# A change to a kernel

A Trainium2 kernel in Tile for eight cores. Each change is traced through the code before it is run; then its result is given, and at the end why.

## The inputs

From the reference program:

~~~python
kernel_name = 'mk_xattn_ffn_d1_seqx_r4_7cc1a6'
~~~

The reference program's inputs, by name, type and shape, before any split over the cores:

~~~text
x: bfloat16 [4, 1024, 256]
ctx_1024: bfloat16 [4, 77, 256]
L0_xattn_w_q: bfloat16 [256, 256]
L0_xattn_b_q: bfloat16 [256]
L0_xattn_w_kv: bfloat16 [512, 256]
L0_xattn_b_kv: bfloat16 [512]
L0_xattn_w_out: bfloat16 [256, 256]
L0_xattn_b_out: bfloat16 [256]
L0_ffn_wg: bfloat16 [256, 8]
L0_ffn_fc1_w: bfloat16 [8, 1024, 256]
L0_ffn_fc1_b: bfloat16 [8, 1024]
L0_ffn_fc2_w: bfloat16 [8, 1024, 256]
L0_ffn_fc2_b: bfloat16 [8, 256]
L0_ffn_ln_gamma: bfloat16 [256]
L0_ffn_ln_beta: bfloat16 [256]
~~~

## The kernel

This version passes the check below.

~~~python
import contextlib
import numpy as np
import ml_dtypes
import concourse.bass as bass
import concourse.tile as tile
from concourse import mybir
from concourse.libnrt import PhysicalAddress, get_dma_mask_from_physical, logical_to_physical_core_id
F32 = mybir.dt.float32
BF16 = mybir.dt.bfloat16
F16 = mybir.dt.float16
I32 = mybir.dt.int32
U32 = mybir.dt.uint32
AX = mybir.AxisListType
OP = mybir.AluOpType
ACTF = mybir.ActivationFunctionType
ET = mybir.EngineType
P = 128
D = 256
T = 4
NTOK = 512
NH = 16
HD = 16
NK = 77
E = 8
HF = 1024
HC = 8
CAP = 1280.0
NSLOT = 1024
EPS_LN = 1e-5
EPS_GATE = 1.1920929e-07
GROUP = [list(range(8))]
def input_shard_spec():
    return {
        "x": (("core_a", "core_b"), "hbm", None),
        "ctx_1024": (("core_a", "core_b"), None, None),
        "L0_ffn_fc1_w": (("core_a", "core_b", "hbm"), None, None),
    }
NG = 3
GH = [6, 6, 4]
GW = 512
CH = [(g, j, min(P, GH[g] * NK - j * P), 6 * g + ([0, 1, 3, 4] if g < 2 else [0, 1, 1])[j])
      for g in range(NG) for j in range(4 if g < 2 else 3)]
NC = len(CH)
def _const(nc, name, arr, dt):
    np_dt = {BF16: ml_dtypes.bfloat16, F32: np.float32, F16: np.float16}[dt]
    return nc.inline_tensor(np.ascontiguousarray(arr).astype(np_dt), name=name)
def kernel(tc, ins, outs):
    with contextlib.ExitStack() as st:
        _kernel(tc, ins, outs, st)
def _kernel(tc, ins, outs, st):
    nc = tc.nc
    x, ctx = ins["x"], ins["ctx_1024"]
    out = outs[0]
    def nosync(a, b):
        tc.add_manual_dep(a.ins, b.ins.name, mybir.DependencyInfo(mybir.DependencyClass.NoSync, mybir.DependencyReason.DATA), reason="order")
    def sync(a, b):
        tc.add_manual_dep(a.ins, b.ins.name, mybir.DependencyInfo(mybir.DependencyClass.Sync, mybir.DependencyReason.DATA), reason="order")
    ar = np.arange(P)
    blk = (ar[:, None] // HD == np.arange(6)[None, :]).astype(np.float32)
    up = (ar[:, None] < ar[None, :]).astype(np.float32)
    lo = (ar[:, None] > ar[None, :]).astype(np.float32)
    vm = np.zeros((P, NC, 3), np.float32)
    for n, (gi, j, r, h0) in enumerate(CH):
        for q in range(r):
            vm[q, n, 6 * gi + (j * P + q) // NK - h0] = 1.0
    vm2 = vm.reshape(P, -1)
    bfc = np.concatenate([np.eye(P), blk, up, lo, np.ones((P, P)), vm2], axis=1)
    c_bf = _const(nc, "c_bf", bfc, BF16)
    NBF = bfc.shape[1]
    selst = np.zeros((32, NG, GW), np.float32)
    for gi in range(NG):
        for q in range(GH[gi] * NK):
            selst[q // NK, gi, q] = -1.0
    c_sel = _const(nc, "c_sel", selst, BF16)
    c_io = _const(nc, "c_io", np.broadcast_to(np.arange(1, NSLOT + 1)[None, :], (P, NSLOT)), F16)
    scanpat = np.tile(np.array([0, 1, 1, 1.0]), 16)
    f32c = np.concatenate([np.broadcast_to(np.concatenate([np.arange(8), np.ones(32), scanpat])[None, :], (P, 104)),
                           np.arange(8)[None, :] * P + ar[:, None]], axis=1)
    c_f32 = _const(nc, "c_f32", f32c, F32)
    pref = (np.arange(8)[None, :] < np.arange(8)[:, None]).astype(np.float32)
    c_pref = _const(nc, "c_pref", pref, F32)
    cp = st.enter_context(tc.sbuf_pool(name="cp", bufs=1))
    wp = st.enter_context(tc.sbuf_pool(name="wp", bufs=1))
    sp = st.enter_context(tc.sbuf_pool(name="sp", bufs=1))
    front = contextlib.ExitStack()
    psa = front.enter_context(tc.psum_pool(name="psa", bufs=2))
    def pt_(tag, shape, dt=F32, name="t"):
        return psa.tile(shape, dt, tag=tag, name=name, bufs={"pa": 2, "pp": 3, "po": 1, "pt": 2}[tag])
    st.enter_context(tc.manual_schedule(engines={ET.PE, ET.Activation, ET.DVE, ET.Pool}))
    x_sb = sp.tile([P, T, D], BF16, name="x_sb")
    xv = x[0].rearrange("(p t) d -> p t d", t=T)
    idt = cp.tile([P, P + 6], BF16, name="idt")
    ident, blkm = idt[:, 0:P], idt[:, P:P + 6]
    nc.sync.dma_start(out=x_sb[:, 0:2], in_=xv[:, 0:2])
    nc.scalar.dma_start(out=x_sb[:, 2:4], in_=xv[:, 2:4])
    nc.scalar.dma_start(out=idt[:], in_=c_bf[:, 0:P + 6])
    ctx_sb = sp.tile([NK, D], BF16, name="ctx_sb")
    nc.scalar.dma_start(out=ctx_sb[:], in_=ctx[0])
    wkv_n = wp.tile([P, 4, D], BF16, name="wkv_n")
    nc.sync.dma_start(out=wkv_n[:], in_=ins["L0_xattn_w_kv"].rearrange("(c p) i -> p c i", p=P))
    wq_n = wp.tile([P, 2, D], BF16, name="wq_n")
    nc.sync.dma_start(out=wq_n[:], in_=ins["L0_xattn_w_q"].rearrange("(c p) i -> p c i", p=P))
    w1_n = wp.tile([P, HC, D], BF16, name="w1_n", tag="w1y")
    nc.sync.dma_start(out=w1_n[:], in_=ins["L0_ffn_fc1_w"][0].rearrange("(p c) d -> p c d", c=HC))
    kc = cp.tile([P, NBF - P - 6], BF16, name="kc")
    nc.sync.dma_start(out=kc[:], in_=c_bf[:, P + 6:])
    upm, lom, ones = (kc[:, i * P:(i + 1) * P] for i in range(3))
    vmask = kc[:, 3 * P:].rearrange("p (j h) -> p j h", h=3)
    wo_n = wp.tile([P, 2, D], BF16, name="wo_n")
    nc.sync.dma_start(out=wo_n[:], in_=ins["L0_xattn_w_out"].rearrange("(c p) i -> p c i", p=P))
    zero = cp.tile([P, 512], BF16, name="zero")
    nc.vector.memset(zero[:], 0.0)
    eps = cp.tile([P, 1], F32, name="eps")
    nc.vector.memset(eps[:], EPS_LN)
    brow = cp.tile([3, D], BF16, name="brow")
    bkv = ins["L0_xattn_b_kv"].rearrange("(h two d) -> two h d", two=2, d=HD)
    nc.gpsimd.dma_start(out=brow[0:1, :], in_=ins["L0_xattn_b_q"][None, :])
    nc.gpsimd.dma_start(out=brow[1:2, :].rearrange("p (h d) -> p h d", d=HD), in_=bkv[0][None])
    nc.gpsimd.dma_start(out=brow[2:3, :], in_=ins["L0_xattn_b_out"][None, :])
    pads = cp.tile([P, 2, D], BF16, name="pads")
    kbd = sp.tile([P, NG, GW], BF16, name="kbd")
    for gi in range(NG):
        nc.vector.memset(kbd[0:96, gi, GH[gi] * NK:], 0.0)
    nc.vector.memset(kbd[64:96, 2, :], 0.0)
    mpads = [sp.tile([P, NG, P], BF16, name="mpad%d" % i) for i in range(2)]
    qT = sp.tile([P, NG, NTOK], BF16, name="qT")
    nc.vector.memset(qT[64:96, 2], 0.0)
    nc.vector.memset(qT[96:128], 0.0)
    wqT = wp.tile([P, 2, 320], BF16, name="wqT")
    nc.gpsimd.memset(pads[:], 0.0)
    nc.gpsimd.memset(wqT[:, :, 256:], 0.0)
    wg_sb = cp.tile([P, 2, E], BF16, name="wg_sb")
    nc.gpsimd.dma_start(out=wg_sb[:], in_=ins["L0_ffn_wg"].rearrange("(c p) e -> p c e", p=P))
    nc.gpsimd.dma_start(out=pads[0:1, 0, :].rearrange("p (h d) -> p h d", d=HD), in_=bkv[1][None])
    nc.gpsimd.dma_start(out=pads[0:1, 1, :], in_=ins["L0_xattn_b_out"][None, :])
    for i in range(2):
        nc.gpsimd.memset(mpads[i][:], 0.0)
    nc.sync.dma_start(out=kbd[96:128], in_=c_sel[:, :, :])
    fcol = cp.tile([P, f32c.shape[1]], F32, name="fcol")
    nc.sync.dma_start(out=fcol[:], in_=c_f32[:, :])
    iota_e, ones32, scanp, slotidx = fcol[:, 0:8], fcol[:, 8:40], fcol[:, 40:104], fcol[:, 104:112]
    iota = cp.tile([P, NSLOT], F16, name="iota")
    nc.sync.dma_start(out=iota[:], in_=c_io[:, :])
    b1_bf = cp.tile([P, E, HC], BF16, name="b1_bf")
    rows = cp.tile([8, D], BF16, name="rows")
    prow = cp.tile([1, 8], F32, name="prow")
    ga_bc = cp.tile([P, D], BF16, name="ga_bc")
    be_bc = cp.tile([P, D], BF16, name="be_bc")
    w2 = wp.tile([P, E, HC, D], BF16, name="w2")
    w2_loads = [nc.sync.dma_start(out=w2[:, e], in_=ins["L0_ffn_fc2_w"][e].rearrange("(p c) d -> p c d", c=HC)) for e in range(E)]
    act_set = nc.scalar.preload_act_table_set("natural_log_exp_and_others")
    def warm(n):
        z = pt_("pa", [P, 512], name="warm")
        for _ in range(n):
            nc.tensor.matmul(z[:], zero[:, 0:P], zero[:], start=True, stop=True)
    st1 = sp.tile([P, T, 6], F32, name="st1")
    mv1 = sp.tile([P, T, 2], F32, name="mv1")
    rs1 = sp.tile([P, T], F32, name="rs1")
    nb1 = sp.tile([P, T], F32, name="nb1")
    xh1 = sp.tile([P, T, D], BF16, name="xh1")
    xh1T = sp.tile([P, 2, T, P], BF16, name="xh1T")
    wkvT = wp.tile([P, 2, 2 * D], BF16, name="wkvT")
    woT = wp.tile([P, 2, 2, P], BF16, name="woT")
    ctxT = sp.tile([P, 2, 9, NK], BF16, name="ctxT")
    xT = sp.tile([P, 2, T, P], BF16, name="xT")
    bcol = cp.tile([P, 16], F32, name="bcol")
    bqk = cp.tile([P, NG, 3], F32, name="bqk")
    bob = cp.tile([P, 2], BF16, name="bob")
    warm(8)
    for h in range(2):
        for t in (2 * h, 2 * h + 1):
            nc.vector.bn_stats(st1[:, t, :], x_sb[:, t, :])
        for t in (2 * h, 2 * h + 1):
            nc.vector.bn_aggr(mv1[:, t, :], st1[:, t, :])
        ts = slice(2 * h, 2 * h + 2)
        nc.scalar.activation(rs1[:, ts], mv1[:, ts, 1], ACTF.Ln, bias=eps[:])
        nc.scalar.activation(rs1[:, ts], rs1[:, ts], ACTF.Exp, scale=-0.5)
    def norm1(t):
        nc.vector.tensor_scalar(xh1[:, t, :], x_sb[:, t, :], mv1[:, t, 0:1], rs1[:, t:t + 1], OP.subtract, OP.mult)
    def x1T(h):
        xp = pt_("pa", [P, 2, 2, P], BF16, name="xTp")
        for c in range(2):
            for t in range(2):
                nc.tensor.transpose(xp[:, c, t, :], xh1[:, 2 * h + t, c * P:(c + 1) * P], ident)
        return xp
    cTp = pt_("pp", [P, 2, P], BF16, name="cTp")
    for c in range(2):
        nc.tensor.transpose(cTp[:, c, 0:NK], ctx_sb[:, c * P:(c + 1) * P], ident[0:NK, 0:NK])
    norm1(0)
    norm1(1)
    nc.vector.tensor_copy(ctxT[:, :, 0, :], cTp[:, :, 0:NK])
    wkvp = pt_("pt", [P, 2, 4, P], BF16, name="wkvp")
    for ci in range(2):
        for co in range(4):
            nc.tensor.transpose(wkvp[:, ci, co, :], wkv_n[:, co, ci * P:(ci + 1) * P], ident)
    wkvs = wkvp[:].rearrange("p i a o -> p i (a o)").rearrange("p i (h two d) -> p two i h d", two=2, d=HD)
    wkvd = wkvT[:].rearrange("p i (two h d) -> p two i h d", two=2, d=HD)
    nc.scalar.copy(wkvd[:, 0], wkvs[:, 0])
    norm1(2)
    norm1(3)
    wqp = pt_("pp", [P, 2, 2, P], BF16, name="wqp")
    for ci in range(2):
        for co in range(2):
            nc.tensor.transpose(wqp[:, ci, co, :], wq_n[:, co, ci * P:(ci + 1) * P], ident)
    xp0 = x1T(0)
    nc.scalar.copy(wqT[:, :, 0:256], wqp[:].rearrange("p i a o -> p i (a o)"))
    pb = pt_("pt", [P, 20], BF16, name="pb")
    for gi in range(NG):
        w = 16 * GH[gi]
        nc.tensor.transpose(pb[0:w, 4 * gi:4 * gi + 3], brow[:, 96 * gi:96 * gi + w], ident[0:3, 0:3])
    for c in range(2):
        nc.tensor.transpose(pb[:, 12 + 4 * c:15 + 4 * c], brow[:, c * P:(c + 1) * P], ident[0:3, 0:3])
    xp1 = x1T(1)
    nc.vector.tensor_copy(xh1T[:, :, 0:2], xp0[:])
    nc.vector.tensor_copy(bqk[0:96, 0:2], pb[0:96, 0:8].rearrange("p (g k) -> p g k", k=4)[:, :, 0:3])
    nc.vector.tensor_copy(bqk[0:64, 2], pb[0:64, 8:11])
    nc.scalar.copy(xh1T[:, :, 2:4], xp1[:])
    pk = pt_("po", [P, NG, NK], name="pk")
    for gi in range(NG):
        w = P if gi < 2 else 64
        for ci in range(2):
            nc.tensor.matmul(pk[0:w, gi], wkvT[:, ci, 96 * gi:96 * gi + w], ctxT[:, ci, 0, :], start=(ci == 0), stop=(ci == 1))
    kT = sp.tile([P, NG, NK], BF16, name="kT")
    def kbias(gi):
        w = 16 * GH[gi]
        nc.vector.tensor_scalar(kT[0:w, gi], pk[0:w, gi], bqk[0:w, gi, 1:2], None, OP.add)
    def kb(eng, gi):
        w, n = 16 * GH[gi], GH[gi]
        eng.tensor_tensor(kbd[0:w, gi, 0:n * NK].rearrange("p (h k) -> p h k", k=NK), kT[0:w, gi, None, :].to_broadcast([w, n, NK]),
                          blkm[0:w, 0:n, None].to_broadcast([w, n, NK]), OP.mult)
    kbias(0)
    kbias(2)
    kb(nc.gpsimd, 2)
    kb(nc.vector, 0)
    kbias(1)
    kb(nc.gpsimd, 1)
    for c in range(2):
        nc.gpsimd.tensor_copy(ctxT[:, c, 1:9, :], ctxT[:, c, 0:1, :].to_broadcast([P, 8, NK]))
    def q_mm(h, gi):
        w = 16 * GH[gi]
        ts = slice(2 * h * P, 2 * (h + 1) * P)
        pq = pt_("pp", [P, 2 * P], name="pq")
        for ci in range(2):
            nc.tensor.matmul(pq[:], wqT[:, ci, 96 * gi:96 * gi + P], xh1T[:, ci].rearrange("p t q -> p (t q)")[:, ts], start=(ci == 0), stop=(ci == 1))
        nc.scalar.activation(qT[0:w, gi, ts], pq[0:w], ACTF.Identity, bias=bqk[0:w, gi, 0:1])
    GO = [0, 2, 1]
    for gi in GO:
        q_mm(0, gi)
    nc.vector.tensor_copy(bob[:], pb[:, 14:19:4])
    w1_all = wp.tile([P, E, 2, HC, P], BF16, name="w1_all")
    w1t = wp.tile([P, 2, HC, P], BF16, name="w1t")
    wt = {}
    def w1_T(c):
        wt[c] = pt_("pt", [P, HC, P], BF16, name="w1p")
        for hc in range(HC):
            nc.tensor.transpose(wt[c][:, hc, :], w1_n[:, hc, c * P:(c + 1) * P], ident)
    def w1_c(c, h):
        if c == 0:
            nc.scalar.copy(w1t[:, c, 4 * h:4 * h + 4], wt[c][:, 4 * h:4 * h + 4])
        else:
            nc.vector.tensor_copy(w1t[:, c], wt[c][:])
    def w1_send():
        with tc.collective(replica_groups=GROUP, shared_outs=[w1_all[:]], sems=1) as cc:
            (recv,) = cc.sems
            inc = cc.remote_dma_broadcast_einops(
                w1_all[:].rearrange("p e c h q -> p e (c h q)"), w1t[:].rearrange("p c h q -> p (c h q)"),
                remote_sem=recv, repeat="R p f -> S p R f")
            cc.wait_inc(recv, inc, acquire=[w1_all[:]])
    pa, pp = {}, {}
    def R_mm(t, gi):
        n = GH[gi]
        pa[t, gi] = pt_("pa", [P, 6, NK], name="pa")
        nc.tensor.matmul(pa[t, gi][:, 0:n, :], qT[:, gi, t * P:(t + 1) * P], kbd[:, gi, 0:n * NK], start=True, stop=True)
    def R_red(t, gi):
        n = GH[gi]
        nc.vector.tensor_reduce(mpads[t % 2][:, gi, 96:96 + n], pa[t, gi][:, 0:n, :], AX.X, OP.max)
    def R(t, *gis):
        for gi in gis:
            R_mm(t, gi)
            R_red(t, gi)
    def max_T(t):
        pm = pt_("pt", [P, NG, P], BF16, name="pm")
        for gi in range(NG):
            nc.tensor.transpose(pm[:, gi, :], mpads[t % 2][:, gi, :], ident)
        return nc.scalar.copy(qT[96:128, :, t * P:(t + 1) * P], pm[96:128])
    pT = sp.tile([P, NC, NTOK], BF16, name="pT", tag="big")
    def s_mm(t, gi):
        pp[t, gi] = pt_("pp", [P, 4, P], name="pp")
        for j in range(4 if gi < 2 else 3):
            nc.tensor.matmul(pp[t, gi][:, j, :], kbd[:, gi, j * P:(j + 1) * P], qT[:, gi, t * P:(t + 1) * P], start=True, stop=True)
    def s_exp(t, gi):
        m = 4 if gi < 2 else 3
        return nc.scalar.activation(pT[:, 4 * gi:4 * gi + m, t * P:(t + 1) * P], pp[t, gi][:, 0:m], ACTF.Exp, scale=0.25)
    vst = sp.tile([P, NC, 3, HD + 1], BF16, name="vst")
    vfirst = sp.tile([P, NH, HD + 1], BF16, name="vfirst")
    ctx9 = ctxT[:].rearrange("p c r k -> p c (r k)")
    def vstack(lo_, hi_):
        pv = pt_("pt", [P, 8, 3, HD], name="pv")
        for n in range(lo_, hi_):
            gi, j, r, h0 = CH[n]
            h = h0 * HD
            for ci in range(2):
                nc.tensor.matmul(pv[:, n - lo_], ctx9[:, ci, j * P:(j + 1) * P], wkvT[:, ci, D + h:D + h + 3 * HD], start=(ci == 0), stop=False)
            nc.tensor.matmul(pv[:, n - lo_], ones, pads[:, 0, h:h + 3 * HD], start=False, stop=True)
        nc.vector.tensor_tensor(vst[:, lo_:hi_, :, 0:HD], pv[:, 0:hi_ - lo_], vmask[:, lo_:hi_, :, None].to_broadcast([P, hi_ - lo_, 3, HD]), OP.mult)
        if lo_ == 0:
            nc.vector.tensor_copy(vfirst[:, 0:3, 0:HD], vst[:, 0, :, 0:HD])
    wgc = cp.tile([P, 2, E], BF16, name="wgc")
    wog = cp.tile([P, 2, E], BF16, name="wog")
    bog = cp.tile([P, E], BF16, name="bog")
    def router_prep():
        pw = pt_("pt", [P, E], name="pw")
        for c in range(2):
            nc.tensor.matmul(pw[:], ones, wg_sb[:, c, :], start=(c == 0), stop=(c == 1))
        mw = sp.tile([P, E], F32, name="mw")
        nc.vector.tensor_scalar(mw[:], pw[:], 1.0 / D, None, OP.mult)
        nc.vector.tensor_tensor(wgc[:], wg_sb[:], mw[:, None, :].to_broadcast([P, 2, E]), OP.subtract)
    def router_prep2():
        po_ = pt_("pt", [P, 3, E], name="pwo")
        for ci in range(2):
            for c in range(2):
                nc.tensor.matmul(po_[:, ci, :], wo_n[:, c, ci * P:(ci + 1) * P], wgc[:, c, :], start=(c == 0), stop=(c == 1))
        for c in range(2):
            nc.tensor.matmul(po_[0:1, 2, :], bob[:, c:c + 1], wgc[:, c, :], start=(c == 0), stop=(c == 1))
        nc.vector.tensor_copy(wog[:], po_[:, 0:2, :])
        nc.vector.tensor_copy(bog[0:1, :], po_[0:1, 2, :])
    def x_T():
        xq = pt_("pt", [P, 2, T, P], BF16, name="xTp2")
        for c in range(2):
            for t in range(T):
                nc.tensor.transpose(xq[:, c, t, :], x_sb[:, t, c * P:(c + 1) * P], ident)
        nc.vector.tensor_copy(xT[:], xq[:])
    def wo_T():
        wt = pt_("pt", [P, 2, 2, P], BF16, name="wop")
        for ci in range(2):
            for co in range(2):
                nc.tensor.transpose(wt[:, ci, co, :], wo_n[:, co, ci * P:(ci + 1) * P], ident)
        nc.vector.tensor_copy(woT[:], wt[:])
    def rows_T():
        pr = pt_("pt", [P, 16], BF16, name="pr")
        for c in range(2):
            nc.tensor.transpose(pr[:, 8 * c:8 + 8 * c], rows[:, c * P:(c + 1) * P], ident[0:8, 0:8])
        nc.vector.tensor_copy(bcol[:], pr[:])
    x1 = sp.tile([P, T, D], F32, name="x1")
    xh = sp.tile([P, T, D], BF16, name="xh")
    st2 = sp.tile([P, T, 6], F32, name="st2")
    mv2 = sp.tile([P, T, 2], F32, name="mv2")
    rs2 = sp.tile([P, T], F32, name="rs2")
    top = sp.tile([P, T, 8], F32, name="top")
    idx = sp.tile([P, T, 8], U32, name="idx")
    val, vT, pvt, px, po = {}, {}, {}, {}, {}
    def pv_mm(t):
        tok = slice(t * P, (t + 1) * P)
        po[t] = pt_("po", [P, NH, HD + 1], name="po")
        for n, (gi, j, r, h0) in enumerate(CH):
            if n == 0:
                nc.tensor.matmul(po[t][:], pT[:, 0, tok], vfirst[:], start=True, stop=False)
            else:
                nc.tensor.matmul(po[t][:, h0:h0 + 3, :], pT[:, n, tok], vst[:, n], start=False, stop=(n == NC - 1))
    def normv(t):
        rec = sp.tile([P, NH], F32, name="rec", bufs=2)
        nc.vector.reciprocal(rec[:], po[t][:, :, HD])
        val[t] = sp.tile([P, NH, HD], BF16, name="val", bufs=3)
        nc.vector.tensor_tensor(val[t][:], po[t][:, :, 0:HD], rec[:, :, None].to_broadcast([P, NH, HD]), OP.mult)
    def val_T(t):
        pvt[t] = pt_("pt", [P, 2, P], BF16, name="pvt")
        vflat = val[t][:].rearrange("p h d -> p (h d)")
        for c in range(2):
            nc.tensor.transpose(pvt[t][:, c, :], vflat[:, c * P:(c + 1) * P], ident)
    def vT_c(t):
        vT[t] = sp.tile([P, 2, P], BF16, name="vT", bufs=4)
        return nc.scalar.copy(vT[t][:], pvt[t][:])
    def logits(t):
        if t == 0:
            px["l"] = pt_("pt", [P, T, E], name="pl")
        pl = px["l"][:, t]
        for c in range(2):
            nc.tensor.matmul(pl, vT[t][:, c, :], wog[:, c, :], start=(c == 0), stop=False)
        for c in range(2):
            nc.tensor.matmul(pl, xT[:, c, t, :], wgc[:, c, :], start=False, stop=False)
        nc.tensor.matmul(pl, ones, bog[:], start=False, stop=True)
    def proj(t):
        o = pt_("pa", [P, D], name="px")
        px[t] = o
        for c in range(2):
            nc.tensor.matmul(o[:], vT[t][:, c, :], woT[:, c].rearrange("p co o -> p (co o)"), start=(c == 0), stop=False)
        nc.tensor.matmul(o[:], ident, x_sb[:, t, :], start=False, stop=False)
        nc.tensor.matmul(o[:], ones, pads[:, 1, :], start=False, stop=True)
    def x1_c(t):
        nc.scalar.copy(x1[:, t, :], px[t][:])
    def top2(t):
        pl = px["l"][:, t]
        nc.vector.max(top[:, t, :], pl)
        nc.vector.max_index(idx[:, t, :], top[:, t, :], pl)
    def stats(t):
        nc.vector.bn_stats(st2[:, t, :], x1[:, t, :])
        nc.vector.bn_aggr(mv2[:, t, :], st2[:, t, :])
    def rstd2(lo_, hi_):
        ts = slice(lo_, hi_)
        nc.scalar.activation(rs2[:, ts], mv2[:, ts, 1], ACTF.Ln, bias=eps[:])
        nc.scalar.activation(rs2[:, ts], rs2[:, ts], ACTF.Exp, scale=-0.5)
    x1b = sp.tile([P, T, D], F32, name="x1b")
    inc = sp.tile([P, 1 + E * T], BF16, name="inc")
    xgT = sp.tile([P, 2, NSLOT + 512], BF16, name="xgT")
    ye = [sp.tile([P, 2, 512], BF16, name="ye%d" % i) for i in range(2)]
    b1c = cp.tile([P, E, HC], F32, name="b1c")
    one1 = cp.tile([1, P], F32, name="one1")
    g = nc.gpsimd
    g.memset(vfirst[:], 0.0)
    g.tensor_copy(vst[:, :, :, HD], vmask)
    g.tensor_copy(vfirst[:, 0:3, HD], vmask[:, 0, :])
    g.memset(bog[:], 0.0)
    g.memset(inc[:, 0:1], 0.0)
    g.memset(one1[:], 1.0)
    g.dma_start(out=rows[:], in_=ins["L0_ffn_fc2_b"][:, :])
    g.dma_start(out=b1_bf[:], in_=ins["L0_ffn_fc1_b"].rearrange("e (p c) -> p e c", c=HC))
    g.dma_start(out=be_bc[:], in_=ins["L0_ffn_ln_beta"][None, :].to_broadcast([P, D]))
    g.dma_start(out=ga_bc[:], in_=ins["L0_ffn_ln_gamma"][None, :].to_broadcast([P, D]))
    pid = g.partition_id()
    g.dma_start(out=prow[:], in_=c_pref[bass.ds(pid, 1), :])
    nc.scalar.copy(wkvd[:, 1], wkvs[:, 1])
    R(0, 0, 2)
    for gi in GO:
        q_mm(1, gi)
    R(0, 1)
    w1_T(0)
    w1_c(0, 0)
    R_mm(1, 0)
    max_T(0)
    w1_c(0, 1)
    R_red(1, 0)
    R(1, 2, 1)
    for gi in range(NG):
        s_mm(0, gi)
    R(2, 0, 2)
    s_exp(0, 0)
    max_T(1)
    s_exp(0, 1)
    s_exp(0, 2)
    R(2, 1)
    vstack(0, 6)
    vstack(6, NC)
    R_mm(3, 0)
    R_mm(3, 2)
    s_mm(1, 0)
    max_T(2)
    R_red(3, 0)
    R_red(3, 2)
    s_mm(1, 1)
    s_mm(1, 2)
    for gi in range(NG):
        s_exp(1, gi)
    R(3, 1)
    pv_mm(0)
    normv(0)
    max_T(3)
    for gi in range(NG):
        s_mm(2, gi)
    w1_T(1)
    w1_c(1, 0)
    w1_send()
    pv_mm(1)
    normv(1)
    router_prep()
    val_T(0)
    s_exp(2, 0)
    hold = vT_c(0)
    for d in w2_loads[5:]:
        sync(d, hold)
    s_exp(2, 1)
    s_exp(2, 2)
    x_T()
    s_mm(3, 0)
    wo_T()
    router_prep2()
    s_mm(3, 1)
    s_mm(3, 2)
    s_exp(3, 0)
    val_T(1)
    vT_c(1)
    s_exp(3, 1)
    s_exp(3, 2)
    pv_mm(2)
    normv(2)
    val_T(2)
    vT_c(2)
    logits(0)
    top2(0)
    logits(1)
    top2(1)
    pv_mm(3)
    normv(3)
    proj(0)
    x1_c(0)
    logits(2)
    top2(2)
    val_T(3)
    vT_c(3)
    stats(0)
    logits(3)
    top2(3)
    proj(1)
    x1_c(1)
    proj(2)
    x1_c(2)
    proj(3)
    x1_c(3)
    rows_T()
    for b in (xgT[:, :, NSLOT:], ye[0][:], ye[1][:]):
        g.memset(b, 0.0)
    g.tensor_copy(b1c[:], b1_bf[:])
    warm(2)
    front.close()
    ps = st.enter_context(tc.psum_pool(name="ps", bufs=4))
    def b1(shape, dt=F32, name="b1t"):
        return ps.tile(shape, dt, tag="b1", name=name, bufs=4)
    def b2(shape, dt=F32, name="b2t"):
        return ps.tile(shape, dt, tag="b2", name=name, bufs=2)
    nb2 = sp.tile([P, T], F32, name="nb2")
    mk = sp.tile([P, 2, E, T], BF16, name="mk")
    nc.vector.tensor_tensor(mk[:], idx[:, :, 0:2].rearrange("p t k -> p k t")[:, :, None, :].to_broadcast([P, 2, E, T]),
                            iota_e[:, None, :, None].to_broadcast([P, 2, E, T]), OP.is_equal)
    anyf = sp.tile([P, E, T], F32, name="anyf")
    nc.vector.tensor_tensor(anyf[:], mk[:, 0], mk[:, 1], OP.add)
    nc.vector.tensor_tensor_scan(inc[:, 1:], ones32, anyf[:].rearrange("p e t -> p (e t)"), 0.0, OP.mult, OP.add)
    pc = b1([P, 17], name="pc")
    X = inc[:, 0:33:4]
    nc.tensor.matmul(pc[:, 0:8], lom, X[:, 0:8], start=True, stop=False)
    nc.tensor.matmul(pc[:, 0:8], upm, X[:, 1:9], start=False, stop=True)
    nc.tensor.matmul(pc[:, 8:17], ones, X, start=True, stop=True)
    incl = sp.tile([P, 2, E, T], BF16, name="incl")
    nc.vector.tensor_tensor_scan(incl[:].rearrange("p k e t -> p (k e t)"), scanp, mk[:].rearrange("p k e t -> p (k e t)"),
                                 0.0, OP.mult, OP.add)
    pcc = b1([P, 32], name="pcc")
    nc.tensor.matmul(pcc[:, 0:16], upm, incl[:, :, :, T - 1], start=True, stop=True)
    nc.tensor.matmul(pcc[:, 16:32], ones, incl[:, :, :, T - 1], start=True, stop=True)
    wz = b1([P, 512], name="warm")
    for _ in range(6):
        nc.tensor.matmul(wz[:], zero[:, 0:P], zero[:], start=True, stop=True)
    stats(1)
    rstd2(0, 2)
    def xhat(t):
        if t < 2:
            g.tensor_scalar(xh[:, t, :], x1[:, t, :], mv2[:, t, 0:1], rs2[:, t:t + 1], OP.subtract, OP.mult)
        else:
            nc.scalar.activation(xh[:, t, :], x1[:, t, :], ACTF.Identity, bias=nb2[:, t:t + 1], scale=rs2[:, t:t + 1])
    xhat(1)
    xhat(0)
    pos = sp.tile([P, E, T], F32, name="pos")
    nc.vector.tensor_tensor(pos[:], pc[:, 0:8, None].to_broadcast([P, E, T]), inc[:, 1:].rearrange("p (e t) -> p e t", t=T), OP.add)
    slm = sp.tile([P, 2, E, T], F32, name="slm")
    nc.vector.tensor_tensor(slm[:], mk[:], pos[:, None, :, :].to_broadcast([P, 2, E, T]), OP.mult)
    slot = sp.tile([P, 2, T], F32, name="slot")
    nc.vector.tensor_reduce(slot[:], slm[:].rearrange("p k e t -> p k t e"), AX.X, OP.add)
    nsum = sp.tile([P, T], F32, name="nsum")
    half2 = sp.tile([P, T], F32, name="half2")
    nc.vector.scalar_tensor_tensor(nsum[:], slot[:, 0], -1.0, slot[:, 1], OP.mult, OP.subtract)
    nc.vector.tensor_tensor(half2[:], slot[:, 0], slot[:, 1], OP.max)
    nc.vector.scalar_tensor_tensor(half2[:], half2[:], 2.0, nsum[:], OP.mult, OP.add)
    S = sp.tile([P, T, NSLOT], BF16, name="S")
    engs = {nc.tensor: ET.PE, nc.scalar: ET.Activation, nc.vector: ET.DVE}
    meti = sp.tile([P, 16], I32, name="meti")
    offs_f = sp.tile([P, 9], F32, name="offs_f")
    nf = sp.tile([P, 8], F32, name="nf")
    moves = {}
    def load_widths(eng):
        _, n = nc.values_load_multi_w_load_instructions(
            meti[0:1, 8:16], engines=[engs[eng]], min_val=1, max_val=NTOK,
            skip_runtime_bounds_check_because="each of 512 tokens picks an expert at most once")
        for e in range(E):
            moves[eng, e] = eng.move_shape([eng.shape_register(e)], [[(1, n[e])]])
    dd = {}
    def dist(t):
        dd[t] = sp.tile([P, NSLOT], F16, name="dd", bufs=2)
        if t in (0, 3):
            nc.scalar.activation(dd[t][:], iota[:], ACTF.Abs, bias=nsum[:, t:t + 1], scale=2.0)
        else:
            nc.vector.tensor_scalar(dd[t][:], iota[:], 2.0, nsum[:, t:t + 1], OP.mult, OP.add)
            du = dd[t][:].bitcast(mybir.dt.uint16)
            nc.vector.tensor_scalar(du, du, 0x7FFF, None, OP.bitwise_and)
    def pick(t):
        nc.vector.tensor_scalar(S[:, t, :], dd[t][:], half2[:, t:t + 1], None, OP.is_equal)
    pg = [b2([P, 2, 512], name="pg") for half in range(2)]
    def gather(t, first, last):
        for half in range(2):
            for c in range(2):
                nc.tensor.matmul(pg[half][:, c, :], xh[:, t, c * P:(c + 1) * P], S[:, t, half * 512:(half + 1) * 512],
                                 start=first, stop=last)
    dist(0)
    dist(1)
    pick(1)
    stats(2)
    stats(3)
    rstd2(2, 4)
    g.tensor_tensor(nb2[:, 2:4], mv2[:, 2:4, 0], rs2[:, 2:4], OP.mult)
    g.tensor_scalar(nb2[:, 2:4], nb2[:, 2:4], -1.0, None, OP.mult)
    pick(0)
    dist(3)
    dist(2)
    xhat(2)
    xhat(3)
    pick(2)
    mine = sp.tile([1, 16], F32, name="mine")
    every = sp.tile([1, 8, 16], F32, name="every")
    cum = sp.tile([P, 16], F32, name="cum")
    def counts():
        nc.vector.tensor_copy(cum[:], pcc[:, 0:16])
        nc.vector.tensor_copy(mine[:], pcc[0:1, 16:32])
        with tc.collective(replica_groups=GROUP, shared_outs=[every[:]], sems=1) as cc:
            (recv,) = cc.sems
            inc_ = cc.remote_dma_broadcast_einops(every[:], mine[:], remote_sem=recv, repeat="R p f -> S p R f")
            cc.wait_inc(recv, inc_, acquire=[every[:]])
    ex = sp.tile([P, T, 8], F32, name="ex")
    nc.vector.tensor_tensor(ex[:], top[:], top[:, :, 0:1].to_broadcast([P, T, 8]), OP.subtract)
    pick(3)
    nc.vector.tensor_tensor(ex[:], ex[:], rs2[:, :, None].to_broadcast([P, T, 8]), OP.mult)
    nc.scalar.activation(ex[:], ex[:], ACTF.Exp)
    silu_set = nc.scalar.preload_act_table_set("silu_and_others")
    nc.vector.tensor_copy(offs_f[:], pc[:, 8:17])
    nc.vector.tensor_tensor(nf[:], offs_f[:, 1:9], offs_f[:, 0:8], OP.subtract)
    nc.vector.tensor_copy(meti[:, 0:8], offs_f[:, 0:8])
    nc.vector.tensor_scalar(meti[:, 8:16], nf[:], 1.0, None, OP.max)
    counts()
    _, offs = nc.values_load_multi_w_load_instructions(
        meti[0:1, 0:8], engines=[ET.DVE], min_val=0, max_val=NSLOT,
        skip_runtime_bounds_check_because="an exclusive count of 1024 picks")
    load_widths(nc.vector)
    load_widths(nc.scalar)
    gather(1, True, False)
    gather(0, False, False)
    gather(2, False, False)
    gather(3, False, True)
    load_widths(nc.tensor)
    gate = sp.tile([P, 2, T], F32, name="gate")
    def gates_local():
        esum = sp.tile([P, T, 1], F32, name="esum")
        nc.vector.tensor_reduce(esum[:], ex[:], AX.X, OP.add)
        nc.vector.reciprocal(esum[:], esum[:])
        sc2 = sp.tile([P, T, 2], F32, name="sc2")
        nc.vector.tensor_tensor(sc2[:], ex[:, :, 0:2], esum[:].to_broadcast([P, T, 2]), OP.mult)
        gs = sp.tile([P, T], F32, name="gs")
        nc.vector.tensor_reduce(gs[:], sc2[:], AX.X, OP.add)
        nc.vector.tensor_scalar(gs[:], gs[:], EPS_GATE, None, OP.max)
        nc.vector.reciprocal(gs[:], gs[:])
        nc.vector.tensor_tensor(gate[:], sc2[:].rearrange("p t k -> p k t"), gs[:, None, :].to_broadcast([P, 2, T]), OP.mult)
    for t in range(T):
        g.tensor_tensor(x1b[:, t, :], x1[:, t, :], be_bc[:], OP.add)
    for half in range(2):
        hs = slice(half * 512, half * 512 + 512)
        nc.vector.tensor_copy(xgT[:, 0, hs], pg[half][:, 0])
        nc.scalar.copy(xgT[:, 1, hs], pg[half][:, 1])
    gslot = sp.tile([P, 8], F32, name="gslot")
    adj = sp.tile([1, 3, 16], F32, name="adj")
    gd = sp.tile([P, E, T], BF16, name="gd")
    se = sp.tile([P, 8, 8], F32, name="se")
    gx = {}
    def gates_a():
        evw = sp.tile([1, 8, 16], F32, name="evw")
        ev = nc.vector.tensor_tensor(evw[:], every[:], prow[:, :, None].to_broadcast([1, 8, 16]), OP.mult)
        nosync(ev, staged[1])
        nc.vector.tensor_reduce(adj[:, 0, :], evw[:].rearrange("p r f -> p f r"), AX.X, OP.add)
        nc.vector.tensor_reduce(adj[:, 1, :], every[:].rearrange("p r f -> p f r"), AX.X, OP.add)
        nc.vector.tensor_copy(adj[:, 2, 0:8], adj[:, 0, 0:8])
        nc.vector.tensor_tensor(adj[:, 2, 8:16], adj[:, 0, 8:16], adj[:, 1, 0:8], OP.add)
        ge = sp.tile([P, 8, 9], F32, name="ge")
        nc.vector.tensor_tensor(ge[:], slotidx[:, :, None].to_broadcast([P, 8, 9]), offs_f[:, None, :].to_broadcast([P, 8, 9]), OP.is_ge)
        nc.vector.tensor_tensor(se[:], ge[:, :, 0:8], ge[:, :, 1:9], OP.subtract)
    def gates_b():
        gx["p"] = b1([P, 16], name="pad_")
        nc.tensor.matmul(gx["p"][:], one1[:], adj[:, 2, :], start=True, stop=True)
    def gates_c():
        thr = sp.tile([P, 16], F32, name="thr")
        nc.vector.scalar_tensor_tensor(thr[:], gx["p"][:], -1.0, cum[:], OP.add, OP.add)
        gl = sp.tile([P, 16, T], F32, name="gl")
        mkf = mk[:].rearrange("p k e t -> p (k e) t")
        nc.vector.tensor_tensor(gl[:], incl[:].rearrange("p k e t -> p (k e) t"), thr[:, :, None].to_broadcast([P, 16, T]), OP.add)
        nc.vector.tensor_tensor(gl[:], gl[:], mkf, OP.mult)
        loc = sp.tile([P, 2, T], F32, name="loc")
        nc.vector.tensor_reduce(loc[:], gl[:].rearrange("p (k e) t -> p k t e", k=2), AX.X, OP.add)
        nc.vector.scalar_tensor_tensor(gate[:], loc[:], CAP, gate[:], OP.is_lt, OP.mult)
        gd2 = sp.tile([P, 2, E, T], F32, name="gd2")
        nc.vector.tensor_tensor(gd2[:], mk[:], gate[:, :, None, :].to_broadcast([P, 2, E, T]), OP.mult)
        nc.vector.tensor_tensor(gd[:], gd2[:, 0], gd2[:, 1], OP.add)
    def gates_d():
        pgs = b1([P, 8, E], name="pgs")
        for j in range(8):
            for t in range(T):
                nc.tensor.matmul(pgs[:, j, :], S[:, t, j * P:(j + 1) * P], gd[:, :, t], start=(t == 0), stop=(t == T - 1))
        nc.vector.tensor_tensor(se[:], pgs[:], se[:], OP.mult)
        nc.vector.tensor_reduce(gslot[:], se[:], AX.X, OP.add)
    ST = sp.tile([P, HC, NTOK], BF16, name="ST")
    def sgt(j):
        pst = b1([P, T, P], BF16, name="pst")
        for t in range(T):
            nc.tensor.transpose(pst[:, t, :], S[:, t, j * P:(j + 1) * P], ident)
        nc.vector.tensor_copy(ST[:, j, :], pst[:].rearrange("p t q -> p (t q)"))
    yT = sp.tile([P, 2, NSLOT + 512], BF16, name="yT")
    xge = [sp.tile([P, 2, 512], BF16, name="xge%d" % i) for i in range(2)]
    hT = [sp.tile([P, HC, 512], BF16, name="hT%d" % i) for i in range(2)]
    allo = sp.tile([P, T, 8, D], BF16, name="allo", tag="big")
    last_silu = []
    def shaped(eng, ap, e):
        return ap.shape_from_register(eng.shape_register(e))
    staged = {}
    def stage(e):
        staged[e] = nc.vector.tensor_copy(xge[e % 2][:], xgT[:, :, bass.ds(offs[e], 512)])
    def fc1_pair(e, k):
        src = xgT if e == 0 else xge[e % 2]
        ph = b2([P, 2, 512], name="ph")
        for i in range(2):
            for c in range(2):
                m = nc.tensor.matmul(shaped(nc.tensor, ph[:, i, :], e), w1_all[:, e, c, 2 * k + i, :], shaped(nc.tensor, src[:, c, 0:512], e),
                                     start=(c == 0), stop=(c == 1))
                nosync(m, moves[nc.tensor, e])
        for i in range(2):
            hc = 2 * k + i
            a = nc.scalar.activation(shaped(nc.scalar, hT[e % 2][:, hc, :], e), shaped(nc.scalar, ph[:, i, :], e), ACTF.Silu,
                                     bias=b1c[:, e, hc:hc + 1])
            nosync(a, moves[nc.scalar, e])
            nosync(a, silu_set)
            last_silu[:] = [a]
    def fc2_pair(e, k, py):
        for c2 in range(2):
            for hc in (2 * k, 2 * k + 1):
                m = nc.tensor.matmul(shaped(nc.tensor, py[c2][:], e), w2[:, e, hc, c2 * P:(c2 + 1) * P],
                                     shaped(nc.tensor, hT[e % 2][:, hc, :], e), start=(hc == 0), stop=(hc == HC - 1))
                nosync(m, moves[nc.tensor, e])
    def evac(e, py):
        for c2 in range(2):
            bias = bcol[:, 8 * c2 + e:8 * c2 + e + 1]
            v = nc.vector.tensor_scalar(shaped(nc.vector, ye[e % 2][:, c2, :], e), shaped(nc.vector, py[c2][:], e), bias, None, OP.add)
            nosync(v, moves[nc.vector, e])
        if e == E - 1:
            for c2 in range(2):
                nc.vector.tensor_copy(yT[:, c2, bass.ds(offs[e], 512)], ye[e % 2][:, c2, :])
        else:
            nc.vector.tensor_copy(yT[:, :, bass.ds(offs[e], 512)], ye[e % 2][:])
    def new_py():
        return [b1([P, 512], name="py") for _ in range(2)]
    extra = {0: [gates_a, lambda: sgt(0)], 1: [gates_b, lambda: sgt(1), lambda: sgt(2)], 2: [gates_c, lambda: sgt(3)], 3: [gates_d, lambda: sgt(4)],
             4: [lambda: sgt(5), lambda: sgt(6)], 5: [lambda: sgt(7)], 6: []}
    stage(1)
    stage(2)
    gates_local()
    for k in range(4):
        fc1_pair(0, k)
    for e in range(E - 1):
        py = new_py()
        last = e + 1 == E - 1
        if last:
            py7 = new_py()
            fc1_pair(7, 0)
            fc2_pair(6, 0, py)
            fc2_pair(6, 1, py)
            fc1_pair(7, 1)
            fc2_pair(6, 2, py)
            fc2_pair(6, 3, py)
            fc2_pair(7, 0, py7)
            fc1_pair(7, 2)
            fc2_pair(7, 1, py7)
            fc1_pair(7, 3)
            fc2_pair(7, 2, py7)
        else:
            for k in range(4):
                fc1_pair(e + 1, k)
                fc2_pair(e, k, py)
        if e + 3 < E:
            stage(e + 3)
        evac(e, py)
        for f in extra[e]:
            f()
    fc2_pair(E - 1, 3, py7)
    tl = nc.scalar.preload_act_table_set("natural_log_exp_and_others")
    nosync(tl, last_silu[0])
    evac(E - 1, py7)
    y = wp.tile([P, HC, D], BF16, name="y", tag="w1y")
    for q in range(4):
        pyt = b1([P, 2, D], BF16, name="pyt")
        for j in range(2):
            for c in range(2):
                nc.tensor.transpose(pyt[:, j, c * P:(c + 1) * P], yT[:, c, (q * 2 + j) * P:(q * 2 + j + 1) * P], ident)
        for j in range(2):
            jj = q * 2 + j
            if jj % 2 == 0 or jj == 7:
                nc.vector.tensor_scalar(y[:, jj, :], pyt[:, j, :], gslot[:, jj:jj + 1], None, OP.mult)
            else:
                nc.scalar.mul(y[:, jj, :], pyt[:, j, :], gslot[:, jj:jj + 1])
    st3 = sp.tile([P, T, 6], F32, name="st3")
    mv3 = sp.tile([P, T, 2], F32, name="mv3")
    rs3 = sp.tile([P, T], F32, name="rs3")
    fin = sp.tile([P, T, D], BF16, name="fin")
    ov = out.rearrange("b s d -> (b s) d").rearrange("(r p t) d -> p r t d", r=8, t=T)
    pcb, tms = {}, {}
    def comb(t):
        pcb[t] = b1([P, D], name="pcb")
        for j in range(HC):
            nc.tensor.matmul(pcb[t][:], ST[:, j, t * P:(t + 1) * P], y[:, j, :], start=(j == 0), stop=False)
        nc.tensor.matmul(pcb[t][:], ident, xh[:, t, :], start=False, stop=True)
        nc.vector.bn_stats(st3[:, t, :], pcb[t][:])
        nc.vector.bn_aggr(mv3[:, t, :], st3[:, t, :])
        tl2 = nc.scalar.activation(rs3[:, t:t + 1], mv3[:, t, 1:2], ACTF.Ln, bias=eps[:])
        nosync(tl2, tl)
        nc.scalar.activation(rs3[:, t:t + 1], rs3[:, t:t + 1], ACTF.Exp, scale=-0.5)
        tms[t] = sp.tile([P, D], F32, name="tm", bufs=2)
        nc.vector.scalar_tensor_tensor(tms[t][:], pcb[t][:], mv3[:, t, 0:1], ga_bc[:], OP.subtract, OP.mult)
    for t in range(T):
        comb(t)
        nc.vector.scalar_tensor_tensor(fin[:, t, :], tms[t][:], rs3[:, t:t + 1], x1b[:, t, :], OP.mult, OP.add)
    with tc.collective(replica_groups=GROUP, shared_outs=[allo[:]], sems=T) as cc:
        for arm in tc.SwitchCoreId([ET.Pool, ET.SP], n=512):
            me = arm.logical % 8
            ph_ = [logical_to_physical_core_id(arm.logical - me + r, arm.node_id_4, trn_type="TRN2") for r in range(8)]
            pa = PhysicalAddress.from_phys(ph_[0], node_id=arm.node_id_4)
            masks = [get_dma_mask_from_physical(p_, ph_[0]) for p_ in ph_]
            for t in range(T):
                cc.remote_dma(allo[:, t, me, :], fin[:, t, :], remote_sem=cc.sems[t], pid=pa.pnc, routing_id=pa.rid,
                              dma_engine_mask=masks[me])
            if me == 0:
                for t in range(T):
                    cc.wait_inc(cc.sems[t], sum(bin(m).count("1") for m in masks), acquire=[allo[:, t]])
                for t in range(T):
                    nc.sync.dma_start(out=ov[:, :, t], in_=allo[:, t])
~~~

## The check

Each version is built for the chip and then run in the instruction-level simulator with its race detector on. The run must end, and the outputs must be finite and agree with the reference within bounds. A version can fail by a data race, a semaphore race, a deadlock, NaN or inf, wrong values, a read of memory that it has not written, or a refusal by the build. The simulator fills memory that was never written with NaN and refuses most reads of bytes that still belong to an earlier tile. Tile gives a tile its slot at its first write; tiles of one tag take their slots in the order in which the code first writes them, while other ready work may be reordered; a deadlock over slots is found when the kernel is built.

## Change 1, to the kernel above

~~~diff
--- before.py
+++ after.py
@@ -251,7 +251,7 @@
     w1t = wp.tile([P, 2, HC, P], BF16, name="w1t")
     wt = {}
     def w1_T(c):
-        wt[c] = pt_("pt", [P, HC, P], BF16, name="w1p")
+        wt[c] = pt_("pt" if c == 0 else "pa", [P, HC, P], BF16, name="w1p")
         for hc in range(HC):
             nc.tensor.transpose(wt[c][:, hc, :], w1_n[:, hc, c * P:(c + 1) * P], ident)
     def w1_c(c, h):
@@ -325,22 +325,22 @@
         nc.vector.tensor_copy(wog[:], po_[:, 0:2, :])
         nc.vector.tensor_copy(bog[0:1, :], po_[0:1, 2, :])
     def x_T():
-        xq = pt_("pt", [P, 2, T, P], BF16, name="xTp2")
+        xq = pt_("pa", [P, 2, T, P], BF16, name="xTp2")
         for c in range(2):
             for t in range(T):
                 nc.tensor.transpose(xq[:, c, t, :], x_sb[:, t, c * P:(c + 1) * P], ident)
         nc.vector.tensor_copy(xT[:], xq[:])
     def wo_T():
-        wt = pt_("pt", [P, 2, 2, P], BF16, name="wop")
+        wt = pt_("pa", [P, 2, 2, P], BF16, name="wop")
         for ci in range(2):
             for co in range(2):
                 nc.tensor.transpose(wt[:, ci, co, :], wo_n[:, co, ci * P:(ci + 1) * P], ident)
-        nc.vector.tensor_copy(woT[:], wt[:])
+        nc.scalar.copy(woT[:], wt[:])
     def rows_T():
-        pr = pt_("pt", [P, 16], BF16, name="pr")
+        pr = pt_("pp", [P, 16], BF16, name="pr")
         for c in range(2):
             nc.tensor.transpose(pr[:, 8 * c:8 + 8 * c], rows[:, c * P:(c + 1) * P], ident[0:8, 0:8])
-        nc.vector.tensor_copy(bcol[:], pr[:])
+        nc.scalar.copy(bcol[:], pr[:])
     x1 = sp.tile([P, T, D], F32, name="x1")
     xh = sp.tile([P, T, D], BF16, name="xh")
     st2 = sp.tile([P, T, 6], F32, name="st2")
@@ -373,7 +373,8 @@
     def logits(t):
         if t == 0:
             px["l"] = pt_("pt", [P, T, E], name="pl")
-        pl = px["l"][:, t]
+        pl = pt_("po", [P, E], name="pl3")[:] if t == 3 else px["l"][:, t]
+        px["l", t] = pl
         for c in range(2):
             nc.tensor.matmul(pl, vT[t][:, c, :], wog[:, c, :], start=(c == 0), stop=False)
         for c in range(2):
@@ -389,7 +390,7 @@
     def x1_c(t):
         nc.scalar.copy(x1[:, t, :], px[t][:])
     def top2(t):
-        pl = px["l"][:, t]
+        pl = px["l", t]
         nc.vector.max(top[:, t, :], pl)
         nc.vector.max_index(idx[:, t, :], top[:, t, :], pl)
     def stats(t):
@@ -454,76 +455,57 @@
     pv_mm(0)
     normv(0)
     max_T(3)
-    for gi in range(NG):
-        s_mm(2, gi)
+    s_mm(2, 0)
+    pv_mm(1)
+    normv(1)
+    s_mm(2, 1)
+    s_mm(2, 2)
+    router_prep()
     w1_T(1)
     w1_c(1, 0)
     w1_send()
-    pv_mm(1)
-    normv(1)
-    router_prep()
+    for gi in range(NG):
+        s_exp(2, gi)
+    s_mm(3, 0)
+    s_mm(3, 1)
+    pv_mm(2)
+    normv(2)
+    s_mm(3, 2)
+    x_T()
+    for gi in range(NG):
+        s_exp(3, gi)
     val_T(0)
-    s_exp(2, 0)
     hold = vT_c(0)
     for d in w2_loads[5:]:
         sync(d, hold)
-    s_exp(2, 1)
-    s_exp(2, 2)
-    x_T()
-    s_mm(3, 0)
-    wo_T()
     router_prep2()
-    s_mm(3, 1)
-    s_mm(3, 2)
-    s_exp(3, 0)
     val_T(1)
     vT_c(1)
-    s_exp(3, 1)
-    s_exp(3, 2)
-    pv_mm(2)
-    normv(2)
+    wo_T()
+    pv_mm(3)
+    normv(3)
     val_T(2)
     vT_c(2)
-    logits(0)
-    top2(0)
-    logits(1)
-    top2(1)
-    pv_mm(3)
-    normv(3)
+    for t in range(3):
+        logits(t)
+    for t in range(3):
+        top2(t)
+    val_T(3)
+    vT_c(3)
+    logits(3)
+    top2(3)
     proj(0)
     x1_c(0)
-    logits(2)
-    top2(2)
-    val_T(3)
-    vT_c(3)
-    stats(0)
-    logits(3)
-    top2(3)
-    proj(1)
-    x1_c(1)
-    proj(2)
-    x1_c(2)
-    proj(3)
-    x1_c(3)
-    rows_T()
     for b in (xgT[:, :, NSLOT:], ye[0][:], ye[1][:]):
         g.memset(b, 0.0)
     g.tensor_copy(b1c[:], b1_bf[:])
-    warm(2)
-    front.close()
-    ps = st.enter_context(tc.psum_pool(name="ps", bufs=4))
-    def b1(shape, dt=F32, name="b1t"):
-        return ps.tile(shape, dt, tag="b1", name=name, bufs=4)
-    def b2(shape, dt=F32, name="b2t"):
-        return ps.tile(shape, dt, tag="b2", name=name, bufs=2)
-    nb2 = sp.tile([P, T], F32, name="nb2")
     mk = sp.tile([P, 2, E, T], BF16, name="mk")
     nc.vector.tensor_tensor(mk[:], idx[:, :, 0:2].rearrange("p t k -> p k t")[:, :, None, :].to_broadcast([P, 2, E, T]),
                             iota_e[:, None, :, None].to_broadcast([P, 2, E, T]), OP.is_equal)
     anyf = sp.tile([P, E, T], F32, name="anyf")
     nc.vector.tensor_tensor(anyf[:], mk[:, 0], mk[:, 1], OP.add)
     nc.vector.tensor_tensor_scan(inc[:, 1:], ones32, anyf[:].rearrange("p e t -> p (e t)"), 0.0, OP.mult, OP.add)
-    pc = b1([P, 17], name="pc")
+    pc = pt_("pt", [P, 17], name="pc")
     X = inc[:, 0:33:4]
     nc.tensor.matmul(pc[:, 0:8], lom, X[:, 0:8], start=True, stop=False)
     nc.tensor.matmul(pc[:, 0:8], upm, X[:, 1:9], start=False, stop=True)
@@ -531,36 +513,54 @@
     incl = sp.tile([P, 2, E, T], BF16, name="incl")
     nc.vector.tensor_tensor_scan(incl[:].rearrange("p k e t -> p (k e t)"), scanp, mk[:].rearrange("p k e t -> p (k e t)"),
                                  0.0, OP.mult, OP.add)
-    pcc = b1([P, 32], name="pcc")
+    pcc = pt_("pt", [P, 32], name="pcc")
     nc.tensor.matmul(pcc[:, 0:16], upm, incl[:, :, :, T - 1], start=True, stop=True)
     nc.tensor.matmul(pcc[:, 16:32], ones, incl[:, :, :, T - 1], start=True, stop=True)
-    wz = b1([P, 512], name="warm")
-    for _ in range(6):
-        nc.tensor.matmul(wz[:], zero[:, 0:P], zero[:], start=True, stop=True)
-    stats(1)
-    rstd2(0, 2)
+    proj(1)
+    x1_c(1)
+    nb2 = sp.tile([P, T], F32, name="nb2")
+    cum = sp.tile([P, 16], F32, name="cum")
+    mine = sp.tile([1, 16], F32, name="mine")
+    offs_f = sp.tile([P, 9], F32, name="offs_f")
+    stats(0)
+    proj(2)
+    x1_c(2)
+    proj(3)
+    x1_c(3)
+    rows_T()
     def xhat(t):
         if t < 2:
             g.tensor_scalar(xh[:, t, :], x1[:, t, :], mv2[:, t, 0:1], rs2[:, t:t + 1], OP.subtract, OP.mult)
         else:
             nc.scalar.activation(xh[:, t, :], x1[:, t, :], ACTF.Identity, bias=nb2[:, t:t + 1], scale=rs2[:, t:t + 1])
-    xhat(1)
-    xhat(0)
     pos = sp.tile([P, E, T], F32, name="pos")
     nc.vector.tensor_tensor(pos[:], pc[:, 0:8, None].to_broadcast([P, E, T]), inc[:, 1:].rearrange("p (e t) -> p e t", t=T), OP.add)
     slm = sp.tile([P, 2, E, T], F32, name="slm")
     nc.vector.tensor_tensor(slm[:], mk[:], pos[:, None, :, :].to_broadcast([P, 2, E, T]), OP.mult)
     slot = sp.tile([P, 2, T], F32, name="slot")
     nc.vector.tensor_reduce(slot[:], slm[:].rearrange("p k e t -> p k t e"), AX.X, OP.add)
+    nc.scalar.copy(offs_f[:], pc[:, 8:17])
+    nc.scalar.copy(cum[:], pcc[:, 0:16])
+    nc.scalar.copy(mine[:], pcc[0:1, 16:32])
+    stats(1)
+    rstd2(0, 2)
+    xhat(1)
+    xhat(0)
     nsum = sp.tile([P, T], F32, name="nsum")
     half2 = sp.tile([P, T], F32, name="half2")
     nc.vector.scalar_tensor_tensor(nsum[:], slot[:, 0], -1.0, slot[:, 1], OP.mult, OP.subtract)
     nc.vector.tensor_tensor(half2[:], slot[:, 0], slot[:, 1], OP.max)
     nc.vector.scalar_tensor_tensor(half2[:], half2[:], 2.0, nsum[:], OP.mult, OP.add)
+    warm(4)
+    front.close()
+    ps = st.enter_context(tc.psum_pool(name="ps", bufs=4))
+    def b1(shape, dt=F32, name="b1t"):
+        return ps.tile(shape, dt, tag="b1", name=name, bufs=4)
+    def b2(shape, dt=F32, name="b2t"):
+        return ps.tile(shape, dt, tag="b2", name=name, bufs=2)
     S = sp.tile([P, T, NSLOT], BF16, name="S")
     engs = {nc.tensor: ET.PE, nc.scalar: ET.Activation, nc.vector: ET.DVE}
     meti = sp.tile([P, 16], I32, name="meti")
-    offs_f = sp.tile([P, 9], F32, name="offs_f")
     nf = sp.tile([P, 8], F32, name="nf")
     moves = {}
     def load_widths(eng):
@@ -600,12 +600,8 @@
     xhat(2)
     xhat(3)
     pick(2)
-    mine = sp.tile([1, 16], F32, name="mine")
     every = sp.tile([1, 8, 16], F32, name="every")
-    cum = sp.tile([P, 16], F32, name="cum")
     def counts():
-        nc.vector.tensor_copy(cum[:], pcc[:, 0:16])
-        nc.vector.tensor_copy(mine[:], pcc[0:1, 16:32])
         with tc.collective(replica_groups=GROUP, shared_outs=[every[:]], sems=1) as cc:
             (recv,) = cc.sems
             inc_ = cc.remote_dma_broadcast_einops(every[:], mine[:], remote_sem=recv, repeat="R p f -> S p R f")
@@ -616,7 +612,6 @@
     nc.vector.tensor_tensor(ex[:], ex[:], rs2[:, :, None].to_broadcast([P, T, 8]), OP.mult)
     nc.scalar.activation(ex[:], ex[:], ACTF.Exp)
     silu_set = nc.scalar.preload_act_table_set("silu_and_others")
-    nc.vector.tensor_copy(offs_f[:], pc[:, 8:17])
     nc.vector.tensor_tensor(nf[:], offs_f[:, 1:9], offs_f[:, 0:8], OP.subtract)
     nc.vector.tensor_copy(meti[:, 0:8], offs_f[:, 0:8])
     nc.vector.tensor_scalar(meti[:, 8:16], nf[:], 1.0, None, OP.max)
~~~

### Trace

**Step 1. Hunks, in order.**
- `w1_T`: the c = 1 tile moves from tag `pt` to `pa`.
- `x_T` and `wo_T` move from `pt` to `pa`. `rows_T` moves from `pt` to `pp`. The `woT` and `bcol` copies move from DVE to ScalarE.
- `logits(3)` gets its own `po` tile, and `px["l", t]` records which view `top2` reads.
- The attention tail is reordered. `pc` and `pcc` become `pt` tiles inside `front`. The six-matmul `wz` block goes, and `warm(2)` becomes `warm(4)` just before a later `front.close()`.
- `offs_f`, `cum` and `mine` are allocated earlier and written by ScalarE. Their DVE copies are removed.

**Step 2. Sizes and banks.** `front` holds pa 2 + pp 3 + po 1 + pt 2 = 8 banks, unchanged. `w1p` is 8·128·2 = 2048 B, `xTp2` is 2·4·128·2 = 2048 B and `wop` is 1024 B; each fits one bank. `pc` is 68 B, `pcc` 128 B, `pl3` 32 B and `pr` 32 B. No tag grows past a bank.

**Step 3. Can the `pa` ring block?** The four compute engines follow code order. The late `pa` first writes are R(3,0), R(3,2), R(3,1), w1p(1), xTp2, wop, px0, px1, px2, px3, warm.
- w1p(1) needs R(3,2)'s slot at the latest; the DVE runs `R_red(3, 2)` and `R(3, 1)` before `normv(0)`, so both R slots free early.
- wop needs w1p(1) read by `nc.vector.tensor_copy(w1t[:, c], wt[c][:])`, which follows `router_prep` on DVE and waits only for PE work ahead of wop.
- px0 needs xTp2 read by the `xT` copy. px1 needs wop read by `nc.scalar.copy(woT[:], wt[:])`, ahead of `x1_c(0)` on ScalarE. px2 needs `x1_c(0)`, px3 needs `x1_c(1)`, and warm needs `x1_c(2)`.

Every releasing reader stands before the new writer in code and waits only on earlier code.

**Step 4. The `pt` ring.** The order is pm2, pm3, pw, pvt0, pwo, pvt1, pvt2, pl, pvt3, pc, pcc.
- pw takes pm2's slot, freed by the ScalarE copy in `max_T(2)`. pvt0 takes pm3's.
- pwo takes pw's slot after `mw` is computed. pvt1 waits for `vT_c(0)`. pvt2 waits for the `wog` and `bog` copies, which precede `normv(3)`.
- pl waits for `vT_c(1)` and pvt3 waits for `vT_c(2)`.
- pc waits for pl's readers, `top2(0..2)`, or for `vT_c(3)`. pcc takes the other slot.

Does anything between pl and pc need a third `pt` slot while pl is live? Only pvt3 comes, and it takes the second. If `logits(3)` still wrote the pl tile the count would be the same. The ring moves.

**Step 5. The `po` and `pp` rings.** `po` has one slot: po0, po1, po2, po3, pl3. Each pv_mm follows the previous `normv` in code: `normv(1)` before `pv_mm(2)`, `normv(2)` before `pv_mm(3)`, `normv(3)` before `logits(3)`. `pp` has three: s(1,·), s(2,·), s(3,·), pr. `s_mm(3, 0)` needs `s_exp(2, 0)`, which is earlier in code and needs only `s_mm(2, 0)`. `pv_mm(2)` needs all three `s_exp(2, gi)`, also earlier. `pr` needs `s_exp(3, 0)`, long done.

**Step 6. SBUF rings.** `val` has bufs=3: `normv(2)` now runs before `val_T(0)`, so val0, val1 and val2 are live together, exactly three. `normv(3)` needs val0's slot, and `val_T(0)` stands earlier on PE. `vT` has bufs=4 for four tokens, so proj can read all of them late. `rec` is used only by DVE.

**Step 7. A cycle across engines around the ScalarE copies?** PE runs pc, then pcc, then proj(1), proj(2), proj(3), `rows_T`. ScalarE runs `x1_c(0)`, `x1_c(1)`, `x1_c(2)`, `x1_c(3)`, `bcol`, `offs_f`, `cum`, `mine`, `rstd2(0, 2)`. DVE runs `mk`, `anyf`, both scans, `stats(0)`, `pos`, `slm`, `slot`, `stats(1)`, `nsum`. The pc matmuls need DVE's first scan, which needs `top2(3)`, which needs `logits(3)`: all earlier. `stats(0)` needs `x1_c(0)`, which needs proj(0), ahead of pc on PE. `rstd2` needs `stats(1)`, which needs `x1_c(1)`. No edge points to later code. The `hold` edge hangs on `vT_c(0)`, as before, which depends on no w2 load, so `sync(d, hold)` closes no loop.

**Step 8. Data read before it is written?** `logits(0)` reads `xT` (x_T earlier), `wog` and `bog` (`router_prep2` earlier) and `wgc` (`router_prep` earlier). `proj(0)` reads `woT`, copied before it. `s_mm(3, 0)` reads the `qT[96:128]` maxima from `max_T(3)`, earlier in code. `top2(t)` uses `px["l", t]`, set in every `logits(t)`; `top2(3)` thus reads pl3, complete over its 8 columns. `px["l"]` and the tuple keys do not collide. `mk` reads all four `idx` columns, and column 3 is written by `top2(3)` ahead of it. `nf`, `meti`, `counts()` and `gates_c` read `offs_f`, `mine` and `cum` under the same names, now written by ScalarE.

**Step 9. Accumulation bits.** `logits(0..2)` share a bank, each starting with `start=(c == 0)`. The Trainium skill's PSUM page says a first matmul clears the bank's written bits but not the data, so only an open group is harmed. Each logits group ends with `stop=True` before the next begins. In pc, the 0:8 group closes before the 8:17 group starts; pcc's two are single matmuls. The sums hold.

**Step 10. Bank collisions.** `pos` (DVE) and `offs_f` (ScalarE) read the same pc bank. The skill's PSUM page counts even two readers on one bank and quadrant as a collision. They access one tile, where Tile serializes any same-bank pair of two engines; the order DVE then ScalarE agrees with code order and gives no cycle. The pcc bank has only PE writes followed by ScalarE reads.

**Step 11. Operands and pool closing.** `copy` of a PSUM source to bf16 or fp32 SBUF on ScalarE is legal, since PSUM reads allow any dtype; `mine` reads partition 0 and writes partition 0. After `front.close()`, remaining names are searched: pc's readers are `pos` and `offs_f`, pcc's are `cum` and `mine`, and px's are `x1_c`; all stand before the close. `nb2`, `cum`, `mine` and `offs_f` are each allocated once. The first `b1` tile is now a `py`, with no reader lost along with `wz`, which nobody read.

**Step 12. Weighing.** No ring holds more live tiles than slots, no moved read precedes its writer, and no removed copy leaves a name unwritten. The riskiest new access is the pc tile in `pt`, read by two engines; it is closed by `nc.scalar.copy(offs_f[:], pc[:, 8:17])` standing before `front.close()` on one tracked tile. The forecast is a pass, with residual risk in slot handling in the reordered tail.

Verdict before the run: it passes the check (chance of passing: 88 in 100).

### Result

The version passed the check.

## Why change 1 passed

A near version deadlocked:

~~~text
concourse.bass_interp.DeadlockException: Deadlock detected!
Tile pr_709 (needed by I-710, InstMatmult from kernel.py::342) is waiting for a slot of tag 'pt' of pool 'psa' (bufs=2); all of that tag's slots are held by pc_676, pcc_682.
If the tiles on a line above must be live at the same time, raise bufs= for their tag or give some of them another tag.
Core 0, ins I-711, InstMatmult from kernel.py::342 deadlocked waiting for instruction I-710, InstMatmult from kernel.py::342 to start in instruction I-711
Core 0, ins I-712, InstTensorCopy from kernel.py::343 deadlocked waiting for instruction I-711, InstMatmult from kernel.py::342 to complete in instruction I-712
[cut]
~~~

From that version to this one:

~~~diff
--- before.py
+++ after.py
@@ -338,5 +338,5 @@
         nc.scalar.copy(woT[:], wt[:])
     def rows_T():
-        pr = pt_("pt", [P, 16], BF16, name="pr")
+        pr = pt_("pp", [P, 16], BF16, name="pr")
         for c in range(2):
             nc.tensor.transpose(pr[:, 8 * c:8 + 8 * c], rows[:, c * P:(c + 1) * P], ident[0:8, 0:8])
~~~

The near version breaks in the slot order of the `psa` tags once `pc` and `pcc` join `pt`, which has two slots. `rows_T()` follows both in code, and on ScalarE `nc.scalar.copy(bcol[:], pr[:])` stands before `nc.scalar.copy(offs_f[:], pc[:, 8:17])` and the two copies that read `pcc`.

With `pr` in `pt`, the near version closes a ring. `pr_709` needs a slot held by `pc_676` or `pcc_682`. Their last readers stand behind the `bcol` copy on ScalarE, and that copy needs `pr`. The message names the two holders and shows I-712 waiting on I-711, which waits on I-710. The readers behind it are in the cut part, so that link comes from the code.

`pr = pt_("pp", [P, 16], BF16, name="pr")` breaks the ring: after the three `s_mm(3, gi)` tiles, `pr` takes the slot that `s_exp(3, 0)` frees, earlier on ScalarE.

In the kernel before the change, `pr` was also in `pt`, but `pc` and `pcc` were `b1` tiles taken after `front.close()`, so they held no `pt` slot. The rule, that a tile waits for a slot of its own tag, comes from the message. The deadlock is reported before any chip run.

The trace in hindsight. The forecast was right. Step 5 decided it: "`pr` needs `s_exp(3, 0)`, long done", which holds because `pp` has 3 slots and the last three tiles before `pr` are s(3,0), s(3,1), s(3,2). Step 7 adds the ScalarE order, with `bcol` ahead of `offs_f`, `cum` and `mine`; it did not join the two into the ring that `pt` would have made. Step 12 ranks the two-engine read of `pc` as riskiest, while the near version broke at the tag of `pr`. The pass settles the residual doubt about slots in the reordered tail for this build.

To carry over. When long-lived PSUM tiles move into a small tag, check every later tile of that tag: if those tiles hold every slot and its reader precedes the holders' readers on the same engine's queue, and that engine follows code order, the slots never free, so raise `bufs=` for the tag, give some of the tiles another tag, or change the order.
